# A change to a kernel

A Trainium2 kernel in raw Bass. Each change is traced through the code before it is run; then its result is given, and at the end why.

## The inputs

From the reference program:

~~~python
kernel_name = 'mk_prb_d2_jaxref_r8_78e25d'
~~~

The reference program's inputs, by name, type and shape:

~~~text
L0_attn_x: float32 [8, 256, 256]
L0_attn_Wq: float32 [256, 256]
L0_attn_Wk: float32 [256, 256]
L0_attn_Wv: float32 [256, 256]
L0_attn_Wo: float32 [256, 256]
L0_ffn_gate_w: float32 [8, 256]
L0_ffn_shared_wg: float32 [352, 256]
L0_ffn_shared_wu: float32 [352, 256]
L0_ffn_shared_wd: float32 [256, 352]
L0_ffn_exp_wg: float32 [8, 176, 256]
L0_ffn_exp_wu: float32 [8, 176, 256]
L0_ffn_exp_wd: float32 [8, 256, 176]
L1_attn_W_d_q: float32 [85, 256]
L1_attn_b_d_q: float32 [85]
L1_attn_q_norm_g: float32 [85]
L1_attn_q_norm_b: float32 [85]
L1_attn_W_u_q: float32 [256, 85]
L1_attn_b_u_q: float32 [256]
L1_attn_W_d_kv: float32 [136, 256]
L1_attn_b_d_kv: float32 [136]
L1_attn_kv_norm_g: float32 [128]
L1_attn_kv_norm_b: float32 [128]
L1_attn_W_u_kv: float32 [384, 128]
L1_attn_b_u_kv: float32 [384]
L1_attn_W_o: float32 [256, 256]
L1_attn_b_o: float32 [256]
L1_ffn_gate_W_packed: int32 [2048, 128]
L1_ffn_gate_scales: float32 [2048, 8]
L1_ffn_up_W_packed: int32 [2048, 128]
L1_ffn_up_scales: float32 [2048, 8]
L1_ffn_down_W_packed: int32 [256, 1024]
L1_ffn_down_scales: float32 [256, 64]
~~~

## The kernel

This version passes the check below. Parts that the changes do not touch are left out, as marked.

~~~python
from contextlib import ExitStack
import concourse.bass as bass
from concourse import mybir
F32 = mybir.dt.float32
F32R = mybir.dt.float32r
BF16 = mybir.dt.bfloat16
F16 = mybir.dt.float16
I32 = mybir.dt.int32
U16 = mybir.dt.uint16
U32 = mybir.dt.uint32
ALU = mybir.AluOpType
ACT = mybir.ActivationFunctionType
AX = mybir.AxisListType
P = 128
D = 256
KD = D // P
BATCHES, SEQ = 8, 256
TOKENS = BATCHES * SEQ
NT = 512
G = TOKENS // NT
EPS = 1e-5
E_FF, N_EXP, SH_FF = 176, 8, 352
T0 = 3
ST_M = [128, 128, SH_FF - 256]
SU_W = SH_FF + N_EXP
HALVES, HG = 2, 2
TT = HG * NT // P
TILES = 23
# ... lines 29 to 34 left out
DENOM = float(D) ** 0.5 / SEQ
MLP = 2048
T1 = MLP // P
H, DH, DN, DR = 16, 16, 8, 8
# ... lines 39 to 48 left out
COLS = 14
# ... lines 50 to 54 left out
O_E = O_SD + T0 * D
# ... lines 56 to 75 left out
QW = 512
NQ = 3 * MLP // QW
# ... lines 78 to 82 left out
NE = 4
def transformer_blocks(nc, xT, xtok, w0, wa, turn_w, biasc, biasv, cols, spread_c, bo, ones_c, ident_c, identb_c,
                       mask_c, ones_rows, route_c, qs4, x1s, w4s, xs0, xs1, ys0, ys1, out):
    ctx = ExitStack()
    with ctx:
        def sb(name, shape, dt, where=ctx):
            return where.enter_context(nc.sbuf_tensor(name, shape, dt))
        def sem(name):
            return ctx.enter_context(nc.semaphore(name))
# ... lines 92 to 95 left out
        lgt0 = sb("lgt0", [P, NT], F32, ct)
# ... lines 97 to 99 left out
        x = sb("x", [P, 2, KD, NT], F32)
# ... lines 101 to 109 left out
        xh1 = sb("xh1", [P, KD, NT], F32R, cx)
        xl1 = sb("xl1", [P, KD, NT], F32R, cx)
        cx.close()
        xc = sb("xc", [P, KD, NT], F32)
        cy = ExitStack()
        yl = sb("yl", [P, KD, SEQ], F32R, cy)
        cy.close()
        sq = sb("sq", [P, KD, NT], F32)
# ... lines 118 to 120 left out
        std = sb("std", [P, NT], F32)
        xh = sb("xh", [P, KD, NT], F32R)
        xl = sb("xl", [P, KD, NT], F32R)
        act = sb("act", [P, 2, NT], F32)
        hf = sb("hf", [P, 2, NT], F32)
        hh = sb("hh", [P, 2, NT], F32R)
        hl = sb("hl", [P, 2, NT], F32R)
        ce = ExitStack()
        hh2 = sb("hh2", [P, NT], F32R, ce)
        hl2 = sb("hl2", [P, NT], F32R, ce)
        ce.close()
        ex = sb("ex", [P, 2, NT], F32)
# ... lines 133 to 150 left out
        lgt1 = sb("lgt1", [P, NT], F32, c0)
# ... lines 152 to 155 left out
        vs = sb("vs", [P, 2, NT], F32, c0)
# ... lines 157 to 164 left out
        vfl = hf
# ... lines 166 to 172 left out
        bout = sb("bout", [P, KD], F32, c1)
# ... lines 174 to 184 left out
        qT = sb("qT", [P, H, SEQ], BF16, c1)
        kT = sb("kT", [P, H, SEQ], BF16, c1)
        mx = sb("mx", [P, 2, H], F32, c1)
        nm = sb("nm", [P, 2, 2, H], BF16, c1)
        mT = sb("mT", [P, SEQ], BF16, c1)
        spread = sb("spread", [P, P], F32R, c1)
        cth = sb("cth", [P, 2, SEQ], F32R, c1)
        ctl = sb("ctl", [P, 2, SEQ], F32R, c1)
        yh = ctl
        qp = sb("qp", [P, 3, KD, SEQ], BF16, c1)
        kp = sb("kp", [P, 3, KD, SEQ], BF16, c1)
        ph = sb("ph", [P, NP, NT], F16)
        pl = sb("pl", [P, NP, NT], F16)
# ... lines 198 to 200 left out
        qf = flat(sq)[:, 0:KD * SEQ].rearrange("p (m t) -> p m t", m=KD)
        c = flat(sq)[:, KD * NT - 2 * C_W:].rearrange("p (t n) -> p t n", t=2)
# ... lines 203 to 206 left out
        acc = ctx.enter_context(nc.psum_tensor("acc", [P, KD, NT], F32))
        ring = [ctx.enter_context(nc.psum_tensor(f"ring{i}", [P, NT], F32)) for i in range(4)]
        pm = ctx.enter_context(nc.psum_tensor("pm", [P, NT], F32))
        pv = ctx.enter_context(nc.psum_tensor("pv", [P, NT], F32))
        s_x = [sem(f"x_in{i}") for i in range(2)]
        s_tok = [sem(f"tokens_in{i}") for i in range(G)]
        s_ident = sem("identity_in")
        s_const = sem("constants_in")
        s_ones = sem("rows_of_ones")
        s_bc = sem("latent_biases_in")
        s_stage = [sem(f"weights_in{i}") for i in range(NS)]
        s_whi = sem("weights_hi")
        s_wlo = [sem(f"weights_split{i}") for i in range(2)]
        s_prep = sem("small_set_up")
        s_zero, s_fill = sem("zeros"), [sem(f"rows_cleared{i}") for i in range(2)]
        s_bx, s_sdx, s_rsx, s_xnn = map(sem, ("token_stats", "token_deviation", "token_inverse", "token_normed"))
        s_xt, s_xh0, s_xl0 = map(sem, ("tokens_turned", "tokens_hi", "tokens_split"))
# ... lines 224 to 229 stand in the diff
            sem, ("v_scaled", "kv", "kv_summed", "vhat", "vhat_hi", "vhat_split"))
        s_oproj = sem("vhat_used")
        s_up, s_lgt, s_lg, s_sig, s_rt, s_pfx = map(
            sem, ("up_ahead", "logit_rows", "logits", "scores", "route_steps", "counts"))
        s_disp = [sem(f"rows_out{i}") for i in range(2)]
        s_xs = [sem(f"rows_in{i}") for i in range(FLIGHT)]
        s_tx, s_xth, s_xtl = map(sem, ("rows_turned", "rows_hi", "rows_split"))
        s_egu, s_sil, s_eh, s_eth, s_hth, s_htl, s_ey, s_yo = map(
            sem, ("expert_gate_up", "expert_activated", "expert_gated", "expert_turned", "expert_hi", "expert_split",
                  "expert_down", "expert_rows"))
        s_yd = [sem(f"expert_rows_out{i}") for i in range(2)]
        s_gat = [sem(f"rows_back{i}") for i in range(4)]
        s_cw0, s_cw, s_cbt, s_cadd = map(sem, ("first_rows_weighted", "rows_weighted", "rows_back_turned",
                                               "routed_added"))
        s_gu, s_act, s_h, s_hh, s_hl, s_dn = map(
            sem, ("gate_up", "activated", "gated", "h_hi", "h_split", "h_used"))
        s_res = sem("residual")
        s_out = sem("stored")
        s_ws = [sem(f"codes_scales_in{i}") for i in range(2)]
        s_bits, s_sclh, s_scll, s_code, s_w4 = map(
# ... lines 250 to 252 left out
        s_cps, s_c, s_bn, s_cstd, s_crs, s_cn, s_ctr, s_ct, s_cth, s_ctl = map(
            sem, ("latents", "latents_biased", "latent_stats", "latent_deviation", "latent_inverse",
                  "latents_normed", "latents_turned", "latents_affine", "latents_hi", "latents_split"))
        s_qkv, s_vb, s_turnw, s_spread = map(sem, ("qkv", "v_biased", "rotary_in_weights", "spread_ready"))
        s_q0, s_qr, s_q1, s_q2 = map(sem, ("q_first", "q_rest", "q_second", "q_third"))
        s_k0, s_kr, s_k1, s_k2 = map(sem, ("k_first", "k_rest", "k_second", "k_third"))
        s_slot = [sem(f"slots_in{i}") for i in range(2)]
        s_s, s_mx, s_nm, s_mtr, s_mT = map(sem, ("score_bank", "score_max", "max_split", "max_turned", "max_in"))
# ... lines 261 to 263 left out
        s_sT, s_e, s_y, s_yst, s_yn = map(
            sem, ("score_bank_turned", "exponentials", "y_bank", "y_steps", "y_normed"))
        s_ytr, s_yh, s_yl, s_ao = map(sem, ("y_turned", "y_hi", "y_split", "y_used"))
        SETUP0, SETUP1 = 2, 2
        SLOTS = 16 * 12
        def xg(n):
            return x[:, n % 2, :, :]
        def exps(n):
            return act[:, n % NE, :] if n % NE < 2 else ex[:, n % NE - 2, :]
        def h_parts(n):
            i = (n % T0 - 1) % 3 if n < T0 * G else n % 2
            return (hh[:, i, :], hl[:, i, :]) if i < 2 else (hh2[:, :], hl2[:, :])
        def h_before(n):
            return n - 3 if n < T0 * G else n - 2
        def ln_bank(n):
            return acc[:, 0, :] if n <= G else ring[2][:, :]
# ... lines 280 to 283 left out
        def logit_part(u):
            rows = slice(ST_M[2], ST_M[2] + N_EXP)
# ... lines 286 to 327 left out
        gates = hf[:, :, :].rearrange("p a (b d) -> p (a b) d", d=D)
# ... lines 329 to 336 left out
        def turned_bank(q):
            return (ring[3][0:E_CH, 0:D], acc[0:E_CH, 1, 0:D])[q % 2]
        def back_bank(c):
            return (acc[:, 0, :] if c < 4 else ring[3])[:, c % 2 * D:(c % 2 + 1) * D]
        def x1_at(g):
            return x1s[:, :, g * NT:(g + 1) * NT]
# ... lines 343 to 356 left out
        def w0k(off, width, k, a, b):
            return slice(off + k * width + a, off + k * width + b)
# ... lines 359 to 381 left out
        def _(sp):
# ... lines 383 to 388 left out
            def x_in(n):
                src = xT[:, :, n * NT:(n + 1) * NT] if n < G else x1_at(n - G)
                sp.dma_start(xg(n), src).then_inc(s_x[n % 2], 16)
            def x1_out(g):
                sp.wait_ge(s_res, g + 1)
                if g:
                    sp.wait_ge(s_out, 16 * g)
                sp.dma_start(x1_at(g), xg(g)).then_inc(s_out, 16)
# ... lines 397 to 407 left out
            def w4_load(c):
                a, b, tile = W4_LOADS[c]
                sp.wait_ge(s_ey, TILES + tile)
                for n in range(a, b):
                    k = step_of(n)
                    sp.wait_ge(s_w4out[k % 2], 16 * (stored(k) + 1))
                for i, dst in enumerate((wh, wl)):
                    sp.dma_start(dst[:, a * QW:b * QW].rearrange("p (n c) -> p n c", c=QW).bitcast(F32),
                                 w4s[:, a:b, i, :]).then_inc(s_w4in[c], 16)
# ... lines 417 to 433 left out
            def small_in(i):
                t, src = ((bc[:, :], biasc.partition_broadcast(P)), (bv[:, :], biasv.partition_broadcast(P)),
                          (gb[:, :], cols), (bout[:, :], bo), (spreadf[:, :], spread_c),
# ... lines 437 to 461 left out
            sp.wait_ge(s_out, 16)
# ... lines 463 to 468 left out
            sp.wait_ge(s_out, 16 * 2)
# ... lines 470 to 472 left out
            sp.wait_ge(s_out, 16 * 3)
# ... lines 474 to 478 left out
            for q in range(HALVES * TILES):
# ... lines 480 to 495 left out
                if q == 4:
                    sp.wait_ge(s_out, 16 * G)
# ... lines 498 to 500 left out
                if q == TILES + 21:
                    w4_load(0)
# ... lines 503 to 506 left out
            w4_load(1)
# ... lines 508 to 511 left out
            def place(nb):
                for m in range(KD):
                    rows = slice(8 * m, 8 * m + 8)
                    def q_slots(part):
                        for i in Q_SLOTS[part]:
                            sp.dma_start(qT[i * DH:(i + 1) * DH, rows, :], qp[:, part, m, :]).then_inc(s_slot[m], 16)
                    def k_slots(part):
                        for i in K_SLOTS[part]:
                            sp.dma_start(kT[i * DH:(i + 1) * DH, rows, :], kp[:, part, m, :]).then_inc(s_slot[m], 16)
                    if nb:
                        sp.wait_ge(s_sT, 12 * nb - 6 + 6 * m)
                    sp.wait_ge(s_q0, 2 * nb + 2)
                    q_slots(0)
                    sp.wait_ge(s_k0, 2 * nb + 2)
                    k_slots(0)
                    sp.wait_ge(s_q1, nb + 1)
                    q_slots(1)
                    sp.wait_ge(s_k1, nb + 1)
                    k_slots(1)
                    sp.wait_ge(s_q2, nb + 1)
                    q_slots(2)
                    sp.wait_ge(s_k2, nb + 1)
# ... lines 534 to 549 stand in the diff
                w_hi, w_lo = lo_hi_w
                pe.matmul(o, w_hi, x_hi, start=first, stop=False, skip_group_check=True)
                pe.matmul(o, w_lo, x_hi, start=False, stop=False, skip_group_check=True)
                return pe.matmul(o, w_hi, x_lo, start=False, stop=last, skip_group_check=True)
            def ln_mean(n):
                m = n - G
                if n > G:
                    pe.wait_ge(s_xsum, m)
                    pe.wait_ge(s_act, T0 * G + (m - 1) * T1 + 10)
                    pe.matmul(ln_bank(n), ones[:, :], xsum, start=True, stop=True).then_inc(s_mean, 1)
                    return
                pe.wait_ge(s_cadd, 4)
                for k in range(KD):
                    mm = pe.matmul(ln_bank(n), ones[:, :], xg(n)[:, k, :], start=k == 0, stop=k == KD - 1)
                mm.then_inc(s_mean, 1)
            def ln_var(n):
# ... lines 566 to 595 left out
            def down(tile_no, col, rows, last, first=False):
                pe.wait_ge(s_hl, tile_no + 1)
                th, tl = h_parts(tile_no)
                for m in range(KD):
                    s = slice(col + m * P, col + (m + 1) * P)
                    mm = prod(acc[:, m, :], (wh[0:rows, s], wl[0:rows, s]), th[0:rows, :], tl[0:rows, :],
                              first, last)
                mm.then_inc(s_dn, 1)
            def turn_tokens(g):
# ... lines 605 to 607 left out
                elif g:
                    pe.wait_ge(s_res, g - 1)
                for k in range(KD):
                    for i in range(4):
                        mm = pe.transpose(acc[:, k, i * P:(i + 1) * P], tokens(g, i)[:, k * P:(k + 1) * P], identf[:, :])
# ... lines 613 to 645 left out
            def shared(g, t):
# ... lines 647 to 656 left out
                for o, off, width in ((ring[gate_bank(t)], O_SG, SH_FF), (up_bank(g, t), O_SU, SU_W)):
                    if t == T0 - 1:
                        rows = width - t * P
                    if o is pm:
                        continue
# ... lines 662 to 677 left out
            def attn_out(g):
                pe.wait_ge(s_vhl, 2 * g + 2)
                pe.wait_ge(s_xl0, KD * min(g + 2, G))
                for m in range(KD):
                    for k in range(KD):
                        s = w0k(O_O, D, k, m * P, (m + 1) * P)
                        mm = prod(acc[:, m, :], (wh[:, s], wl[:, s]), vhh[:, k, :], vhl[:, k, :], k == 0, False)
# ... lines 685 to 699 left out
            def expert_in(q, at):
# ... lines 701 to 705 left out
                for k in range(KD):
                    tok = slice(t * D + k * P, t * D + (k + 1) * P)
                    xi, xo = hh[:, pp % 2, tok], hl[:, pp % 2, tok]
                    cols = bass.ds(at + (O_E + k * 2 * E_FF), 2 * E_FF)
                    pe.matmul(o, xi, wh[:, cols], start=k == 0, stop=False, skip_group_check=True)
                    pe.matmul(o, xi, wl[:, cols], start=False, stop=False, skip_group_check=True)
                    mm = pe.matmul(o, xo, wh[:, cols], start=False, stop=k == KD - 1, skip_group_check=True)
                mm.then_inc(s_egu, 1)
            def turn_gated(q):
# ... lines 715 to 717 left out
                elif q:
                    pe.wait_ge(s_res, G)
# ... lines 720 to 723 left out
            def expert_out(q, at):
# ... lines 725 to 731 left out
                for c in range(2):
                    tok = slice(c * P, (c + 1) * P)
                    gi, go = hth[0:E_CH, q % 2, tok], htl[0:E_CH, q % 2, tok]
                    cols = bass.ds(at + (O_E + 4 * E_FF + c * D), D)
                    pe.matmul(o, gi, wh[0:E_CH, cols], start=c == 0, stop=False, skip_group_check=True)
                    pe.matmul(o, gi, wl[0:E_CH, cols], start=False, stop=False, skip_group_check=True)
                    mm = pe.matmul(o, go, wh[0:E_CH, cols], start=False, stop=c == 1, skip_group_check=True)
                mm.then_inc(s_ey, 1)
            def latents(nb):
# ... lines 741 to 743 left out
                for t in range(2):
                    tok = slice(hb * SEQ + t * P, hb * SEQ + (t + 1) * P)
# ... lines 746 to 795 left out
            at = [None] * HALVES * TILES
            pe.wait_ge(s_rt, ROUTE_STEPS)
            at[0] = expert_at(0)
            for q in range(HALVES * TILES):
                expert_in(q, at[q])
# ... lines 801 to 805 left out
                if q + 1 < HALVES * TILES:
                    if q + 1 == TILES:
                        pe.wait_ge(s_rt, ROUTE_STEPS * HALVES)
                    at[q + 1] = expert_at(q + 1)
# ... lines 810 to 825 left out
                if q >= 2:
                    expert_out(q - 2, at[q - 2])
            turn_gated(HALVES * TILES - 1)
            for q in (HALVES * TILES - 2, HALVES * TILES - 1):
                expert_out(q, at[q])
            def turn_latents(nb):
                pe.wait_ge(s_cn, 4 * (nb + 1))
                for t in range(2):
                    pe.transpose(ring[2][0:D_QR, t * P:(t + 1) * P], cn[:, t, 0:D_QR], identf[:, :])
                    mm = pe.transpose(ring[2][:, SEQ + t * P:SEQ + (t + 1) * P], cn[:, t, D_QR:], identf[:, :])
                mm.then_inc(s_ctr, 1)
            def up_q(nb):
                pe.wait_ge(s_ctl, 2 * nb + 2)
                for m in range(KD):
                    s = slice(A_UQ + m * P, A_UQ + (m + 1) * P)
                    mm = prod(ring[2][:, m * SEQ:(m + 1) * SEQ], (ah[0:D_Q, s], al[0:D_Q, s]), cth[0:D_Q, 0, :],
                              ctl[0:D_Q, 0, :], True, True)
                mm.then_inc(s_qkv, 1)
            def up_k(nb):
# ... lines 845 to 848 left out
                for m in range(KD):
                    s = slice(A_UKV + m * P, A_UKV + (m + 1) * P)
                    o = ring[3][:, m * SEQ:(m + 1) * SEQ]
# ... lines 852 to 856 left out
            def up_v(nb):
                pe.wait_ge(s_qr, 2 * nb + 2)
                off = A_UKV + D
                for t in range(2):
                    th, tl = cth[:, 1, t * P:(t + 1) * P], ctl[:, 1, t * P:(t + 1) * P]
                    o = ring[2][:, t * D:(t + 1) * D]
                    pe.matmul(o, th, ah[:, off:off + D], start=True, stop=False, skip_group_check=True)
                    pe.matmul(o, tl, ah[:, off:off + D], start=False, stop=False, skip_group_check=True)
                    mm = pe.matmul(o, th, al[:, off:off + D], start=False, stop=True, skip_group_check=True)
# ... lines 866 to 887 left out
            def on_diagonal(bank, heads, at, mask):
                blocks = bank[:, :].rearrange("p (n w) -> p n w", n=heads)[:, :, at:at + P]
# ... lines 890 to 900 left out
            def probs(nb, *fills):
                for f in fills:
# ... lines 903 to 912 left out
                    width = SEQ - kt * P
                    for n, h in enumerate(heads):
                        o = ring[f % 2][:, n * width:(n + 1) * width]
                        pe.matmul(o, kT[0:SLOT + 2, h, kt * P:(kt + 1) * P], qT[0:SLOT + 2, h, kt * P:SEQ], start=n == 0,
                                  stop=False, skip_group_check=True)
                    on_diagonal(ring[f % 2], len(heads), 0, maskk).then_inc(s_sT, 1)
            def values(nb, hg):
                n = 4 * nb + hg
                pe.wait_ge(s_pha, 2 * n + 2)
                pe.wait_ge(s_phd, n + 1)
                pe.wait_ge(s_plp, 2 * n + 2)
                pe.wait_ge(s_pld, n + 1)
                if hg == 0:
                    pe.wait_ge(s_mT, nb + 1)
                    pe.wait_ge(s_kr, 2 * (nb + 2 - nb % 2))
                    pe.wait_ge(s_vsp, 4 * (nb + 1))
                else:
                    pe.wait_ge(s_yst, 2 * n - 1)
                bank = ring[3]
                for i in range(2):
                    for hn in range(4):
                        o = bank[:, (4 * i + hn) * 51:(4 * i + hn + 1) * 51]
                        for kt in range(i + 1):
                            if kt == 0:
                                slot, col = (3 * n + hn // 2) % NP, (hn % 2) * SEQ + i * P
                            else:
                                slot, col = (3 * n + 2) % NP, hn * P
                            vv = v3[:, kt, 4 * hg + hn, :, :].rearrange("p s d -> p (s d)")
                            pe.matmul(o, ph[:, slot, col:col + P], vv, start=kt == 0, stop=False,
                                      skip_group_check=True)
                            mm = pe.matmul(o, pl[:, slot, col:col + P], vv, start=False, stop=kt == i,
                                           skip_group_check=True)
                mm.then_inc(s_y, 1)
            def turn_y(nb):
                pe.wait_ge(s_yn, 4 * nb + 4)
                for m in range(KD):
                    for i in range(2):
                        mm = pe.transpose(ring[3][:, m * SEQ + i * P:m * SEQ + (i + 1) * P],
                                          y[:, i, 8 * m:8 * m + 8, :].rearrange("p h d -> p (h d)"), identf[:, :])
                mm.then_inc(s_ytr, 1)
            def project(nb):
                g, hb = nb // 2, nb % 2
                pe.wait_ge(s_yl, nb + 1)
                for m in range(KD):
                    for k in range(KD):
# ... lines 958 to 963 stand in the diff
                for k in range(KD):
                    c = gate_up_at(t, half, k)
                    mm = prod(bank[:, :], (wh[:, c:c + P], wl[:, c:c + P]), xh[:, k, :], xl[:, k, :], k == 0,
                              k == KD - 1)
                return mm
            for g in range(G):
                b0, b1 = 2 * g, 2 * g + 1
                def gate1(t):
                    n = T0 * G + g * T1 + t
                    if g == 0 and t == 0:
                        pe.wait_ge(s_w4, 2 * (step_of(5) + 1))
                    elif g == 0 and t % 4 == 0:
                        pe.wait_ge(s_w4in[t // 4 - 1], 32)
                    if g == 0 and t == 4:
                        pe.wait_ge(s_w4, 4 * NQ)
                    if g == 0 and t == 0:
# ... lines 980 to 993 left out
                def down1(t):
                    if t == 0:
                        pe.wait_ge(s_res, G + g)
# ... lines 997 to 1036 left out
                up_q(b1)
                up1(6)
                down1(5)
                up_k(b1)
                gate1(7)
                probs(b0, 0, 1)
                up_v(b1)
                up1(7)
                probs(b0, 2, 3)
                down1(6)
                probs(b0, 4, 5)
                gate1(8)
                probs(b0, 6, 7)
                values(b0, 0)
                up1(8)
                probs(b0, 8, 9)
# ... lines 1053 to 1062 stand in the diff
                turn_y(b0)
                gate1(10)
                scores(b1, 4, 5)
                up1(10)
                project(b0)
                scores(b1, 6, 7)
                down1(9)
                if g < G - 1:
                    ln_mean(G + g + 1)
                scores(b1, 8, 9)
                gate1(11)
                scores(b1, 10, 11)
                up1(11)
                turn_max(b1)
                down1(10)
                if g < G - 1:
                    ln_var(G + g + 1)
                gate1(12)
                up1(12)
                gate1(13)
                down1(11)
                probs(b1, 0, 1)
                up1(13)
                if g < G - 1:
                    ln_wide(G + g + 1)
                probs(b1, 2, 3)
                down1(12)
                probs(b1, 4, 5)
                gate1(14)
                probs(b1, 6, 7)
                values(b1, 0)
                up1(14)
                probs(b1, 8, 9)
# ... lines 1096 to 1111 stand in the diff
        def _(a):
            def ln_square(n):
                a.wait_ge(s_xc, n - G + 1)
                a.activation(sq[:, :, :], xc[:, :, :], ACT.Square).then_inc(s_sq, 1)
            def ln_std(n):
                a.wait_ge(s_var, n - G + 1)
                a.activation(lnc[:, 0, :], ln_bank(n)[:, 0:4], ACT.Sqrt, bias=epsb[:, :]).then_inc(s_std, 1)
            def ln_hi(n):
                a.wait_ge(s_xn, n - G + 1)
                if n == G:
                    a.wait_ge(s_tx, HALVES * PAIRS - 2)
                a.wait_ge(s_gu, T0 * G + T1 * (n - G))
                a.activation(xh[:, :, :], xc[:, :, :], ACT.Copy).then_inc(s_xh, 1)
            def weights(*which):
                for n in which:
                    a.wait_ge(s_stage[n % NS], 16 * (n // NS + 1))
# ... lines 1128 to 1140 left out
            def split_h(n, rows):
                a.wait_ge(s_h, n + 1)
                if n >= 3:
                    a.wait_ge(s_dn, h_before(n) + 1)
                if n < T0 * G and n % T0 == 1:
                    a.wait_ge(s_oproj, n // T0 + 1)
                a.activation(h_parts(n)[0][0:rows, :], hf[0:rows, n % 2, :], ACT.Copy).then_inc(s_hh, 1)
# ... lines 1148 to 1150 left out
            def tokens_hi(g):
                for k in range(KD):
# ... lines 1153 to 1155 left out
                    a.activation(x_parts(g)[0][:, k, :], acc[:, k, :], ACT.Copy).then_inc(s_xh0, 1)
            def logit_rows(g):
                rows = slice(ST_M[2], ST_M[2] + N_EXP)
# ... lines 1159 to 1216 left out
            for g in range(G):
# ... lines 1218 to 1231 left out
                for t in range(T0):
# ... lines 1233 to 1239 left out
                    if t:
                        split_h(n - 1, ST_M[t - 1])
                    if g < 2:
                        weights(*(((5,), (6,), (7,)), ((10,), (11,), ()))[g][t])
                    if t == T0 - 1:
                        split_h(n, ST_M[t])
# ... lines 1246 to 1283 left out
            def affine_latents(nb):
# ... lines 1285 to 1287 left out
                for w, rows in ((0, D_QR), (1, P)):
                    a.activation(ctf[0:rows, w, :], ring[2][0:rows, w * SEQ:(w + 1) * SEQ], ACT.Identity,
# ... lines 1290 to 1293 left out
            def q_first(nb):
# ... lines 1295 to 1300 left out
                for m in range(KD):
                    a.activation(qp[:, 0, m, :], ring[2][:, m * SEQ:(m + 1) * SEQ], ACT.Identity,
# ... lines 1303 to 1306 left out
            def k_first(nb):
                a.wait_ge(s_qkv, 3 * nb + 2)
                for m in range(KD):
                    a.activation(kp[:, 0, m, :], ring[3][:, m * SEQ:(m + 1) * SEQ], ACT.Identity,
# ... lines 1311 to 1314 left out
            def activate1(n):
                a.wait_ge(s_gate, n - T0 * G + 1)
                a.wait_ge(s_hl, n - 1)
                bank = ring[2] if second_gate((n - T0 * G) % T1) else pm
                a.activation(hf[:, n % 2, :], bank[:, :], ACT.Gelu_apprx_tanh).then_inc(s_act, 1)
            def place_max(nb):
                a.wait_ge(s_mtr, nb + 1)
                a.activation(mT[0:2 * H, :], ring[3][:, :].bitcast(BF16)[0:2 * H, 0:SEQ], ACT.Copy).then_inc(s_mT, 1)
# ... lines 1323 to 1325 left out
            def exponentials(nb, f):
                n = 12 * nb + f
                a.wait_ge(s_sT, n + 1)
                last = n - NE
                if last >= 0 and last % 3 == 2:
                    a.wait_ge(s_pld, last // 3 + 1)
                elif last >= 0:
                    a.wait_ge(s_plp, 2 * (last // 3) + last % 3 + 1)
# ... lines 1334 to 1341 left out
            def y_hi(nb):
                a.wait_ge(s_ytr, nb + 1)
                if nb >= 1:
                    a.wait_ge(s_ao, nb)
                a.activation(yh[:, :, :], ring[3][:, :].rearrange("p (k t) -> p k t", k=KD), ACT.Copy).then_inc(s_yh, 1)
            for g in range(G):
# ... lines 1348 to 1350 left out
                hi = lambda t: split_h(tile(t), P)
# ... lines 1352 to 1363 left out
                if g == 0:
                    a.wait_ge(s_const, 16 * 9)
                    a.wait_ge(s_res, G)
# ... lines 1367 to 1448 left out
        def _(pool):
            def low(dst, src, hi):
                return pool.tensor_tensor(dst, src, hi.bitcast(F32), ALU.subtract)
            def split_h(n, rows):
                pool.wait_ge(s_hh, n + 1)
                th, tl = h_parts(n)
                low(tl[0:rows, :], hf[0:rows, n % 2, :], th[0:rows, :]).then_inc(s_hl, 1)
# ... lines 1456 to 1459 left out
            def w4_parts(k):
# ... lines 1461 to 1463 left out
                at = unit_of(k) * QW
                if in_place(k):
                    pool.wait_ge(s_dn, T0 * G)
                    if at + QW > O_E + E_COLS:
                        pool.wait_ge(s_ey, TILES + 2 * N_EXP)
                    elif at + QW > O_E:
                        pool.wait_ge(s_ey, TILES + N_EXP)
                    hi, lo = wh[:, at:at + QW], wl[:, at:at + QW]
# ... lines 1472 to 1508 left out
            split_h(0, ST_M[0])
            weights(5)
            split_h(1, ST_M[1])
            split_h(2, ST_M[2])
            weights(7, 9)
            split_h(3, ST_M[0])
            split_h(4, ST_M[1])
            split_h(5, ST_M[2])
            rows_out_to(0, 0, 1, 2, 3)
            split_h(6, ST_M[0])
            rows_out_to(0, 4)
            split_h(7, ST_M[1])
            split_h(8, ST_M[2])
# ... lines 1522 to 1527 left out
            split_h(9, ST_M[0])
            w4_parts(2)
            split_h(10, ST_M[1])
            split_h(11, ST_M[2])
# ... lines 1532 to 1552 left out
            pool.wait_ge(s_res, G)
# ... lines 1554 to 1571 left out
            def add_halves(n):
# ... lines 1573 to 1575 left out
                pool.tensor_tensor(xsum, xg(n)[:, 0, :], xg(n)[:, 1, :], ALU.add).then_inc(s_xsum, 1)
            def add_squares(n):
                pool.wait_ge(s_sq, n - G + 1)
                pool.tensor_tensor(sq[:, 0, :], sq[:, 0, :], sq[:, 1, :], ALU.add).then_inc(s_sqsum, 1)
            for g in range(G):
                n0 = T0 * G + g * T1
# ... lines 1582 to 1593 left out
                for t in range(4):
                    if t == 3:
                        split_values(b0)
                    split_h(n0 + t, P)
                    for c in more[t]:
                        rows_back(c)
                for t in range(4, 6):
                    split_h(n0 + t, P)
                split_h(n0 + 6, P)
                if g < G - 1:
                    add_halves(G + g + 1)
                if g == 0:
                    for done in s_w4out:
                        pool.wait_ge(done, 16 * STORES)
                probs_lo(b0, 0, 1)
                split_h(n0 + 7, P)
                probs_lo(b0, 3, 4, 6, 7, 9, 10)
                split_h(n0 + 8, P)
                split_h(n0 + 9, P)
                split_values(b1)
                split_h(n0 + 10, P)
                if g < G - 1:
                    add_squares(G + g + 1)
                for t in range(11, 13):
                    split_h(n0 + t, P)
                probs_lo(b1, 0, 1)
# ... lines 1620 to 1626 stand in the diff
                return v.tensor_tensor(dst, src, hi.bitcast(F32), ALU.subtract)
            def ln_centre(n):
                v.wait_ge(s_cadd, 4 * (n - G + 1))
                v.wait_ge(s_mean, n - G + 1)
                if n == G:
                    v.wait_ge(s_gu, T0 * G)
                mean = ln_bank(n).unsqueeze(1).to_broadcast([P, KD, NT])
                v.tensor_tensor(xc[:, :, :], xg(n), mean, ALU.subtract).then_inc(s_xc, 1)
            def ln_inverse(n):
                v.wait_ge(s_std, n - G + 1)
                if n > G:
                    v.wait_ge(s_wide, n - G)
                v.reciprocal(lnc[:, 1, :], lnc[:, 0, :]).then_inc(s_rstd, 1)
            def ln_scale(n):
                v.wait_ge(s_wide, n - G + 1)
                v.tensor_tensor(xc[:, :, :], xc[:, :, :], ln_bank(n).unsqueeze(1).to_broadcast([P, KD, NT]),
                                ALU.mult).then_inc(s_xn, 1)
            def ln_lo(n):
                v.wait_ge(s_xh, n - G + 1)
                sub(xl[:, :, :], xc[:, :, :], xh[:, :, :]).then_inc(s_xl, 1)
            def weights(*which):
                for n in which:
                    v.wait_ge(s_whi, n + 1)
                    sub(pieces[n][2], staged(n), pieces[n][1]).then_inc(s_wlo[0], 1)
# ... lines 1651 to 1666 left out
            def tokens_lo(g):
                hi, lo = x_parts(g)
                for k in range(KD):
                    v.wait_ge(s_xh0, KD * g + k + 1)
                    sub(lo[:, k, :], acc[:, k, :], hi[:, k, :]).then_inc(s_xl0, 1)
# ... lines 1672 to 1675 left out
            def choose(h, a):
# ... lines 1677 to 1683 left out
                else:
                    v.wait_ge(s_rt, n - 1)
                    v.scalar_tensor_tensor(out=ie(score), in0=first, scalar=-2.0, in1=ie(rt[:, 0, :]), op0=ALU.mult,
                                           op1=ALU.add).then_inc(s_rt, 1)
# ... lines 1688 to 1698 left out
            def shares(h):
                r = ROUTE_STEPS * h
                v.wait_ge(s_rt, r + 11)
                v.tensor_tensor(rs[:, 0, :], pick[:, 0, :], pick[:, 1, :], ALU.add).then_inc(s_rt, 1)
                v.scalar_tensor_tensor(out=total[:, 0, :], in0=best[:, 1, :], scalar=1e-20, in1=best[:, 0, :],
                                       op0=ALU.add, op1=ALU.add).then_inc(s_rt, 1)
# ... lines 1705 to 1710 left out
            def offsets(h):
# ... lines 1712 to 1717 left out
                v.tensor_tensor_scan(incl, rc[:, R_MASK:R_MASK + n], tot, 0.0, ALU.mult, ALU.add).then_inc(s_rt, 1)
                v.wait_ge(s_rt, r + 17)
                v.tensor_scalar(size, ei(incl)[:, :, TT - 1], ROUND, None, ALU.add).then_inc(s_rt, 1)
# ... lines 1721 to 1726 left out
                v.tensor_tensor_scan(end, unit[:, :].to_broadcast([P, N_EXP]), sizes[:, :], 0.0, ALU.mult,
                                     ALU.add).then_inc(s_rt, 1)
                v.wait_ge(s_rt, r + 21)
                v.tensor_tensor(base, end, sizes[:, :], ALU.subtract).then_inc(s_rt, 1)
            def positions(h):
# ... lines 1732 to 1735 left out
                v.tensor_tensor(dest, dest, count_bank(h)[:, 0:n], ALU.add).then_inc(s_rt, 1)
                v.wait_ge(s_rt, r + 24)
                v.tensor_tensor(ei(rt[:, 3, :]), ei(dest), over_i(base), ALU.add).then_inc(s_rt, 1)
# ... lines 1739 to 1742 left out
                v.tensor_reduce(place_f[:, :, :], rt[:, 1:3, :].rearrange("p a (e i) -> p a i e", i=TT), AX.X,
                                ALU.add).then_inc(s_rt, 1)
                v.wait_ge(s_rt, r + 27)
                v.tensor_copy(slot[:, h, :, :], place_f[:, :, :]).then_inc(s_rt, 1)
            def owners(h):
# ... lines 1748 to 1752 left out
                v.tensor_reduce(rt[0:1, 3, 0:24], past, AX.X, ALU.add).then_inc(s_rt, 1)
# ... lines 1754 to 1756 left out
            def attention(g, m):
# ... lines 1758 to 1760 left out
                if g and m == 0:
                    v.wait_ge(s_hl, T0 * g)
                v.tensor_tensor(vfl[:, m, :], ring[(1, 0)[m]][:, :], vs[:, m, :], ALU.mult).then_inc(s_kv, 1)
                v.wait_ge(s_kv, n + 1)
                for b in range(NT // SEQ):
                    cols = slice(b * SEQ, (b + 1) * SEQ)
                    v.tensor_tensor_scan(kvt[:, m, cols], unit[:, :].to_broadcast([P, SEQ]), vfl[:, m, cols], 0.0,
                                         ALU.mult, ALU.add).then_inc(s_scan, 1)
# ... lines 1769 to 1771 left out
            def vhat_lo(g, m):
                v.wait_ge(s_vh, 2 * g + m + 1)
                v.wait_ge(s_vhh, 2 * g + m + 1)
                sub(vhl[:, m, :], vfl[:, m, :], vhh[:, m, :]).then_inc(s_vhl, 1)
            def residual(g):
                v.wait_ge(s_dn, T0 * (g + 1))
                v.wait_ge(s_x[g % 2], 16 * (g // 2 + 1))
                v.tensor_tensor(xg(g), xg(g), acc[:, :, :], ALU.add).then_inc(s_res, 1)
            def rows_lo(pp):
                v.wait_ge(s_xth, pp + 1)
                n = pair_tiles(pp) * D
                sub(hl[:, pp % 2, 0:n], ring[2][:, 0:n], hh[:, pp % 2, 0:n]).then_inc(s_xtl, 1)
# ... lines 1784 to 1789 left out
            def gated_lo(q):
                v.wait_ge(s_hth, q + 1)
                sub(htl[0:E_CH, q % 2, :], turned_bank(q), hth[0:E_CH, q % 2, :]).then_inc(
                    s_htl, 1)
            def weigh_rows(c):
# ... lines 1795 to 1797 left out
                v.scalar_tensor_tensor(out=rows[:, 1, :], in0=rows[:, 1, :], scalar=share[:, h, 1, i:i + 1],
                                       in1=rows[:, 0, :], op0=ALU.mult, op1=ALU.add).then_inc(s_cw, 1)
            def add_rows(c):
# ... lines 1801 to 1803 left out
                to = xg(n)[:, :, i * P:(i + 1) * P]
                v.tensor_tensor(to, to, back_bank(c).rearrange("p (k t) -> p k t", k=KD),
                                ALU.add).then_inc(s_cadd, 1)
            def turn_weights():
# ... lines 1808 to 1814 left out
                v.tensor_tensor(own, own, part(0), ALU.add).then_inc(s_turnw, 1)
# ... lines 1816 to 1832 left out
            def gated(n, bank, rows):
# ... lines 1834 to 1836 left out
                if n >= 2:
                    v.wait_ge(s_hl, n - 1)
                v.tensor_tensor(hf[0:rows, n % 2, :], act[0:rows, n % 2, :], bank[0:rows, :],
# ... lines 1840 to 1901 left out
            seg = (slice(0, D_Q), slice(D_QR, D_QR + D_KV))
            def bias_latents(nb):
# ... lines 1904 to 1907 left out
                v.tensor_tensor(c[:, :, :], ring[2][:, :].rearrange("p (t n) -> p t n", t=2)[:, :, 0:C_W], both(bc[:, :]),
                                ALU.add).then_inc(s_c, 1)
# ... lines 1910 to 1957 left out
            v.wait_ge(s_res, G)
            def gated1(n):
                v.wait_ge(s_act, n + 1)
                v.wait_ge(s_gu, n + 1)
                v.tensor_tensor(hf[:, n % 2, :], hf[:, n % 2, :], pv[:, :], ALU.mult).then_inc(s_h, 1)
# ... lines 1963 to 1972 left out
            def latents_lo(nb):
                for w, rows in ((0, D_QR), (1, P)):
                    v.wait_ge(s_cth, 2 * nb + w + 1)
                    sub(ctl[0:rows, w, :], ctf[0:rows, w, :], cth[0:rows, w, :]).then_inc(s_ctl, 1)
            tiles = lambda bank: bank[:, :].rearrange("p (t n) -> p t n", t=2)
            both = lambda ap: ap.unsqueeze(1).to_broadcast([P, 2, ap.shape[1]])
            def turn_bias():
# ... lines 1980 to 1983 left out
                v.tensor_tensor(bqc[:, 0, :], bqc[:, 0, :], bqc[:, 1, :], ALU.add).then_inc(s_turnw, 1)
            def q_rest(nb):
                v.wait_ge(s_q0, 2 * nb + 2)
                for m in range(KD):
                    v.scalar_tensor_tensor(out=qf[:, m, :], in0=ring[2][:, m * SEQ:(m + 1) * SEQ],
                                           scalar=bqc[:, 0, m:m + 1], in1=qp[:, 0, m, :], op0=ALU.add,
# ... lines 1990 to 1993 left out
            def k_rest(nb):
                v.wait_ge(s_k0, 2 * nb + 2)
                for m in range(KD):
                    v.scalar_tensor_tensor(out=kf[:, m, :], in0=ring[3][:, m * SEQ:(m + 1) * SEQ],
                                           scalar=gb[:, C_BK + m:C_BK + m + 1], in1=kp[:, 0, m, :], op0=ALU.add,
# ... lines 1999 to 2002 left out
            def bias_v(nb):
# ... lines 2004 to 2006 left out
                v.tensor_tensor(vf.rearrange("p t h d -> p t (h d)"), tiles(ring[2]), both(bv[:, :]),
                                ALU.add).then_inc(s_vb, 1)
# ... lines 2009 to 2023 left out
            def normalize(nb, hg):
                n = 4 * nb + hg
                v.wait_ge(s_y, n + 1)
                if n >= 1:
                    v.wait_ge(s_yn, n)
                bank = ring[3][:, 0:8 * 51].rearrange("p (x s d) -> p x d s", x=8, s=3)
                v.tensor_reduce(ys[:, :, :], bank, AX.X, ALU.add).then_inc(s_yst, 1)
                v.wait_ge(s_yst, 2 * n + 1)
                v.reciprocal(yr[:, :], ys[:, :, DH]).then_inc(s_yst, 1)
                v.wait_ge(s_yst, 2 * n + 2)
                v.tensor_tensor(y[:, :, 4 * hg:4 * hg + 4, :],
                                ys[:, :, 0:DH].rearrange("p (i h) d -> p i h d", i=2),
                                yr[:, :].rearrange("p (i h) -> p i h", i=2).unsqueeze(3).to_broadcast([P, 2, 4, DH]),
                                ALU.mult).then_inc(s_yn, 1)
# ... lines 2038 to 2047 left out
            def y_lo(nb):
                v.wait_ge(s_yh, nb + 1)
                if nb >= 1:
                    v.wait_ge(s_ao, nb)
                sub(yl[:, :, :], ring[3][:, :].rearrange("p (k t) -> p k t", k=KD), yh[:, :, :]).then_inc(s_yl, 1)
            for g in range(G):
# ... lines 2054 to 2097 left out
                maxima(b0, 10, 11)
                split_max(b0)
                q_rest(b1)
                tile1(6)
                q_third(b1)
                k_rest(b1)
                bias_v(b1)
                if g == 0:
                    for done in s_w4out:
                        v.wait_ge(done, 16 * STORES)
                probs_hi(b0, 0)
                tile1(7)
                probs_lo(b0, 0)
                k_third(b1)
                probs_hi(b0, 1)
                probs_lo(b0, 1)
# ... lines 2114 to 2121 stand in the diff
                normalize(b0, 3)
                tile1(9)
                maxima(b1, 0, 1, 2, 3)
                y_lo(b0)
                maxima(b1, 4, 5)
                tile1(10)
                maxima(b1, 6, 7)
                if g < G - 1:
                    v.wait_ge(s_vsp, 8 * (g + 1))
                    v.wait_ge(s_ao, 2 * g + 1)
                    ln_centre(G + g + 1)
                maxima(b1, 8, 9, 10, 11)
                split_max(b1)
                tile1(11)
                tile1(12)
                if g < G - 1:
                    ln_inverse(G + g + 1)
                    ln_scale(G + g + 1)
                probs_hi(b1, 0)
                tile1(13)
                probs_lo(b1, 0)
                probs_hi(b1, 1)
                probs_lo(b1, 1)
# ... lines 2145 to 2152 stand in the diff
                normalize(b1, 3)
# ... lines 2154 to 2170 stand in the diff
    f = np.float32
    perm = np.concatenate([np.arange(0, D, 2), np.arange(1, D, 2)])
    def rows2(w):
        return w.reshape(P, KD, -1)
    def tiles(w, n):
        full = np.zeros((n * P, w.shape[1]), f)
        full[:w.shape[0]] = w
        return full.reshape(n, P, -1).transpose(1, 0, 2)
    flat = lambda parts: np.ascontiguousarray(np.concatenate([p.reshape(P, -1) for p in parts], 1))
    def expert(e):
        gate_up = rows2(np.concatenate([a["L0_ffn_exp_wg"][e].T, a["L0_ffn_exp_wu"][e].T], 1))
        down = np.zeros((P, 2, D), f)
        down[:E_CH] = a["L0_ffn_exp_wd"][e].T[:, perm].reshape(2, E_CH, D).transpose(1, 0, 2)
        return [gate_up, down]
    w0 = flat([rows2(a["L0_attn_Wq"].T), rows2(a["L0_attn_Wk"].T), rows2(a["L0_attn_Wv"].T),
               tiles(a["L0_attn_Wo"].T[:, perm], KD),
# ... lines 2187 to 2196 left out
    for m in range(KD):
        to, rows = slice(m * P, m * P + H // KD * DN), kv[8 * m:8 * m + 8, :DN].T.ravel()
# ... lines 2199 to 2202 left out
    values = kv[:, DN:].ravel()
    order_q = np.arange(D).reshape(KD, H // KD, DH).transpose(0, 2, 1).ravel()
    wa = flat([rows2(dn), tiles(a["L1_attn_W_u_q"].T[:, order_q], 1), tiles(keys, 1), tiles(up_kv[:, values], 1),
# ... lines 2206 to 2215 left out
    cols = np.zeros((P, COLS), f)
    cols[:D_Q, 0], cols[:D_Q, 1] = a["L1_attn_q_norm_g"], a["L1_attn_q_norm_b"]
    cols[:, 2], cols[:, 3] = a["L1_attn_kv_norm_g"], a["L1_attn_kv_norm_b"]
    cols[D_Q:D_QR, 0] = 1
    cols[:, C_BK:C_BK + KD] = keys_b.reshape(KD, P).T
    for i, r in enumerate((a["L1_attn_b_u_q"], a["L1_attn_b_u_q"][other], cos, sin)):
        cols[:, C_BQ + KD * i:C_BQ + KD * (i + 1)] = r[order_q].reshape(KD, P).T
# ... lines 2223 to 2240 left out
    return {
        "xT": a["L0_attn_x"].reshape(TOKENS, P, KD).transpose(1, 2, 0), "xtok": xtok, "w0": w0,
        "wa": wa, "turn_w": turn_w.reshape(P, 3 * D), "biasc": np.concatenate([a["L1_attn_b_d_q"], a["L1_attn_b_d_kv"][D_KV:], a["L1_attn_b_d_kv"][:D_KV]]),
        "biasv": a["L1_attn_b_u_kv"][values], "spread_c": spread.reshape(P, P), "cols": cols, "bo": a["L1_attn_b_o"].reshape(P, KD),
        "ones_c": np.full((P, P), 1.0 / D, f), "ident_c": np.eye(P, dtype=f),
        "identb_c": bf16(np.eye(P, dtype=f)), "mask_c": bf16(masks), "route_c": route_c,
        "ones_rows": bf16(np.ones((2, H * SEQ), f)).reshape(2, H, SEQ),
        "qs4": np.stack([q4.astype(np.int32), np.ascontiguousarray(s4, f).view(np.int32)], 2),
    }
def kernel(**inputs):
# ... lines 2251 to 2267 left out
    return np.ascontiguousarray(o.transpose(2, 0, 1)).reshape(BATCHES, SEQ, D)
~~~

## The check

Each version is built for the chip and then run in the instruction-level simulator with its race detector on. The run must end, and the outputs must be finite and agree with the reference within bounds. A version can fail by a data race, a semaphore race, a deadlock, NaN or inf, wrong values, a read of memory that it has not written, or a refusal by the build. The simulator fills memory that was never written with NaN and refuses most reads of bytes that still belong to an earlier tile.

## Change 1, to the kernel above

~~~diff
--- before.py
+++ after.py
@@ -224,6 +224,7 @@
         s_mean, s_xc, s_sq, s_var, s_std = map(sem, ("mean", "centred", "squares", "variance", "deviation"))
         s_rstd, s_xn, s_xh, s_xl = map(sem, ("inverse_deviation", "normed", "normed_hi", "normed_split"))
         s_wide = sem("inverse_on_all_partitions")
+        s_half, s_ao0 = map(sem, ("last_group_first_half_added", "last_projection_first_half"))
         s_xsum, s_sqsum = map(sem, ("feature_halves_added", "square_halves_added"))
         s_v, s_k, s_q = map(sem, ("v_product", "k_product", "q_product"))
         s_vs, s_kv, s_scan, s_vh, s_vhh, s_vhl = map(
@@ -534,16 +535,23 @@
                     k_slots(2)
             for n in range(G, 2 * G + 1):
                 if n > G:
+                    if n == 2 * G:
+                        at = (G - 1) * NT
+                        sp.wait_ge(s_half, 1)
+                        sp.dma_start(out[:, 0, at:], xg(n - 1)[:, 0, :]).then_inc(s_out, 16)
+                        sp.wait_ge(s_res, n)
+                        sp.dma_start(out[:, 1, at:], xg(n - 1)[:, 1, :]).then_inc(s_out, 16)
+                        sp.wait_ge(s_out, 16 * (n + 1))
+                        continue
                     sp.wait_ge(s_res, n)
                     sp.dma_start(out[:, :, (n - 1 - G) * NT:(n - G) * NT], xg(n - 1)).then_inc(s_out, 16)
                     sp.wait_ge(s_out, 16 * n)
                     if n + 1 < 2 * G:
                         x_in(n + 1)
-                if n < 2 * G:
-                    place(2 * (n - G))
-                    if n == G:
-                        w4_load(2)
-                    place(2 * (n - G) + 1)
+                place(2 * (n - G))
+                if n == G:
+                    w4_load(2)
+                place(2 * (n - G) + 1)
         @block.tensor
         def _(pe):
             def prod(o, lo_hi_w, x_hi, x_lo, first, last):
@@ -958,6 +966,8 @@
                         s = w0k(A_O, D, k, m * P, (m + 1) * P)
                         mm = prod(acc[:, m, hb * SEQ:(hb + 1) * SEQ], (ah[:, s], al[:, s]), yh[:, k, :],
                                   yl[:, k, :], False, False)
+                    if nb == BATCHES - 1 and m == 0:
+                        mm.then_inc(s_ao0, 1)
                 mm.then_inc(s_ao, 1)
             def half1(g, t, half):
                 bank = pv if half else ring[2] if second_gate(t) else pm
@@ -1053,10 +1063,10 @@
                 values(b0, 1)
                 probs(b0, 10, 11)
                 down1(7)
+                values(b0, 2)
                 gate1(9)
-                values(b0, 2)
+                values(b0, 3)
                 up1(9)
-                values(b0, 3)
                 scores(b1, 0, 1)
                 down1(8)
                 scores(b1, 2, 3)
@@ -1096,16 +1106,16 @@
                 values(b1, 1)
                 probs(b1, 10, 11)
                 down1(13)
+                values(b1, 2)
                 gate1(15)
-                values(b1, 2)
+                values(b1, 3)
                 up1(15)
-                values(b1, 3)
                 down1(14)
+                turn_y(b1)
                 if g < G - 1:
                     normed(G + g + 1)
                     pe.wait_ge(s_act, T0 * G + (g + 1) * T1)
                     latents(b1 + 1)
-                turn_y(b1)
                 down1(15)
                 project(b1)
         @block.scalar
@@ -1620,7 +1630,8 @@
                 split_h(n0 + 13, P)
                 probs_lo(b1, 3, 4, 6, 7, 9, 10)
                 split_h(n0 + 14, P)
-                split_h(n0 + 15, P)
+                if g < G - 1:
+                    split_h(n0 + 15, P)
         @block.vector
         def _(v):
             def sub(dst, src, hi):
@@ -2114,8 +2125,8 @@
                 normalize(b0, 0)
                 probs_hi(b0, 2)
                 probs_lo(b0, 2)
+                normalize(b0, 1)
                 probs_hi(b0, 3)
-                normalize(b0, 1)
                 probs_lo(b0, 3)
                 normalize(b0, 2)
                 tile1(8)
@@ -2145,8 +2156,8 @@
                 normalize(b1, 0)
                 probs_hi(b1, 2)
                 probs_lo(b1, 2)
+                normalize(b1, 1)
                 probs_hi(b1, 3)
-                normalize(b1, 1)
                 probs_lo(b1, 3)
                 normalize(b1, 2)
                 tile1(14)
@@ -2154,17 +2165,30 @@
                 tile1(15)
                 if g < G - 1:
                     ln_lo(G + g + 1)
+                else:
+                    n = T0 * G + MLP // P * G - 1
+                    v.wait_ge(s_hh, n + 1)
+                    v.wait_ge(s_hl, n)
+                    th, tl = h_parts(n)
+                    sub(tl[:, :], hf[:, n % 2, :], th[:, :]).then_inc(s_hl, 1)
                 y_lo(b1)
                 if g < G - 1:
                     bias_latents(b1 + 1)
                     latent_stats(b1 + 1)
                     latent_spread(b1 + 1)
                 v.wait_ge(s_dn, T0 * G + T1 * (g + 1))
-                v.wait_ge(s_ao, b1 + 1)
-                for j in range(KD):
-                    last = v.scalar_tensor_tensor(out=xg(g)[:, j, :], in0=acc[:, j, :], scalar=bout[:, j:j + 1],
+                def add_out(j):
+                    return v.scalar_tensor_tensor(out=xg(g)[:, j, :], in0=acc[:, j, :], scalar=bout[:, j:j + 1],
                                                   in1=xg(g)[:, j, :], op0=ALU.add, op1=ALU.add)
-                last.then_inc(s_res, 1)
+                if g < G - 1:
+                    v.wait_ge(s_ao, b1 + 1)
+                    add_out(0)
+                    add_out(1).then_inc(s_res, 1)
+                else:
+                    v.wait_ge(s_ao0, 1)
+                    add_out(0).then_inc(s_half, 1)
+                    v.wait_ge(s_ao, b1 + 1)
+                    add_out(1).then_inc(s_res, 1)
 def _layouts(i):
     import numpy as np
     a = {k: np.asarray(v) for k, v in i.items()}
~~~

### Trace

1. Hunks in order.
 - `s_half, s_ao0`: two new semaphores.
 - SP tail: for `n == 2 * G`, two DMAs from `xg(n - 1)` into `out`, waits on s_half, s_res and s_out; the guard around `place` becomes `continue`.
 - PE `project`: s_ao0 on the last matmul of m=0 for batch 7; bank acc[:,0].
 - PE: values(b0,2) and values(b0,3) move ahead of gate1(9) and up1(9); bank ring[3].
 - PE: the same for b1 around gate1(15) and up1(15); turn_y(b1) moves ahead of normed/latents.
 - Pool: split_h(n0+15) is dropped in the last group.
 - Vector: normalize(·,1) moves ahead of probs_hi(·,3), twice.
 - Vector tail: the last split is done there, and `add_out` runs per half in the last group.

2. SP tail counts. G=4, so n runs 4..8. At n=4 nothing is stored; place(0), w4_load(2), place(1) run. At n=5, 6, 7 one store each, waiting s_out 80, 96, 112: four x1_out stores give 64, so these totals agree. At n=8 two stores add 32, giving 144, and the code waits `16 * (n + 1)` = 144. Both DMAs share s_out in flight, and the Trainium skill's DMA page warns that an intermediate value then proves nothing; the only wait here is for the full total, so it is sound. `continue` keeps place(8) from running. Closed.

3. Shapes and ordering of the two stores. `at` = 1536, `out[:, 0, 1536:]` is [128,512], and xg(7)[:,0,:] is [128,512] in SBUF slot 1. The first store waits s_half 1, incremented by add_out(0), the writer of exactly those bytes. The second waits s_res 8: four layer-0 residuals plus four here, the last on add_out(1). While the first store reads feature half 0, Vector writes half 1: disjoint bytes. Closed.

4. Can add_out(0) collide with project(7) in PSUM? acc is [P,2,512] F32, so each m is one 2 KiB bank. add_out(0) reads acc[:,0,:] after `v.wait_ge(s_ao0, 1)`, attached to the last matmul of m=0, k=1. PE then writes only acc[:,1,256:512], another bank. The TensorE page of the Trainium skill says matmuls complete in program order, so every earlier down1 and project(6) write to bank 0 is complete too; s_dn 12+64=76 is also waited. add_out(1) waits s_ao 8. Project(7) is the last PE work. Closed by the s_ao0 wait.

5. The moved last split. n = 12 + 16*4 - 1 = 75, and Pool's dropped index is n0+15 = 60+15 = 75. h_parts(75) takes i = 75 % 2 = 1, so hh[:,1,:] and hl[:,1,:]; hf slot is 1.
 - th: written by ACT, covered by `v.wait_ge(s_hh, n + 1)` = 76.
 - hf: written by Vector gated1(75); ACT's split_h waits s_h 76 first, so s_hh 76 orders that same-engine read after the write's completion.
 - hl[:,1]: last reader is down1 of tile 73; ACT waited s_dn h_before(75)+1 = 74 before its increment, so the write-after-read holds transitively.
 The operands are all SBUF F32/F32R from partition 0, the same form as Vector's `sub` call in `ln_lo`. Closed.

6. Does s_hl now have two incrementers that race? Pool supplies 1..75; Vector waits `s_hl` 75 before issuing its increment to 76. A wait for 75 or less cannot be met by Vector's increment, and 76 only by it. PE down1(15) waits 76. No ambiguity.

7. Deadlock in the last group's tail? Vector: tile1(15), wait s_hh 76, sub, y_lo(7). ACT's split of 75 needs s_h from tile1(15) and s_dn 74 from down1(13); both precede. y_hi(7) needs s_ytr 8, from turn_y(7), which PE issues after down1(14), needing s_hl 75 from Pool's split_h(74). ACT's order of split 75 and y_hi is left out, but neither of the two waits on the other: turn_y(7) precedes down1(15) on PE. Either order drains. Closed.

8. values(b0,2) earlier. With b0=0, n=2: it waits s_pha 6, s_phd 3, s_plp 6, s_pld 3, and s_yst 3.
 - s_yst 3 is the reduce of normalize(0,1), whose s_y 2 comes from values(0,1), earlier on PE.
 - Vector order is now normalize(0), hi(2), lo(2), normalize(1), hi(3), lo(3), normalize(2), tile1(8), normalize(3). So s_yst 3 no longer depends on probs_hi(3), that is on exponential banks 9 and 10.
 - Pool's probs_lo 6 and 7 follow split_h(n0+7); its tile1(7) is ahead of all Vector probs work.
 PE no longer depends on gate1(9) here. ring[3] protection is the s_yst wait itself.

9. values(0,3): waits s_yst 5, the reduce of normalize(0,2), whose s_y 3 was given by values(0,2). Between them gate1(9) runs. Vector needs hi(3) and lo(3) before normalize(2); exponentials 9–11 need s_sT from probs(0; 8,9) and probs(0; 10,11), already issued. tile1(8) needs s_gu of up1(8), earlier. up1(9) follows; it writes pv, read by tile1(8), which does not depend on values(0,3). No cycle in the printed lines.
 Could ACT place activate1(9) ahead of exponential bank 8, so that values(0,2) starves? ACT's schedule is left out; that order would close a cycle, and nothing printed shows it.

10. The b1 copy, g=3, b1=7: values(7,2), n=30, waits s_yst 59 = reduce of normalize(7,1); then gate1(15), values(7,3) waiting 61, up1(15), down1(14). tile1(14) stands after normalize(7,2) and before normalize(7,3). Its inputs gate1(14) and up1(14) precede on PE. Same result.

11. Did normalize between hi(3) and lo(3) serve as spacing for a same-engine read? After the change hi(3) and lo(3) are adjacent, and the Vector page says the DRAIN alone does not make that safe. Bodies are left out, but hi(1), lo(1) and hi(2), lo(2) are adjacent calls in a version that passes, with the same functions, so adjacency alone is likely no fault. normalize itself waits `s_y`, `s_yn` n and its own s_yst steps, with no reliance on hi(3). Closed.

12. turn_y(b1) earlier, g<3. It waits s_yn 4*b1+4, which needs values(b1,3), earlier on PE, and tile1(14). It writes ring[3], whose last reader is normalize(b1,3), covered by the wait. Bias_latents reads ring[2] after latents, so the swap does not put the two in one printed bank. y_hi then writes yh, which is ctl; y_lo writes yl. Latents_lo(b1+1) writes ctl only after bias_latents, behind y_lo in Vector's queue, an order the change leaves alone. normed's body is left out; turn_y waits on nothing normed or latents produces, so the move adds no cycle.

13. Semaphore and space: two more semaphores against the 256 on the core, of which some are reserved, no SBUF growth. `add_out` is defined each trip and used at once with that trip's g; the removed `last` has no other printed use.

14. Weighing. No fault follows from the printed lines. The riskiest new access is Vector's read of acc[:,0,:] while PE writes acc[:,1,:], closed by `v.wait_ge(s_ao0, 1)` and separate banks. The remaining risk is a slot cycle through ACT's unprinted order around values(b,2). The forecast is a pass.

Verdict before the run: it passes the check (chance of passing: 87 in 100).

### Result

The version passed the check.

## Why change 1 passed

A near version failed with a data race:

~~~text
PsumBankConflict: PSUM bank conflict (core 0): PE WRITE(acc) and the earlier DVE READ(acc) both use PSUM bank 0, partitions 0-31, and nothing orders them: the earlier instruction is DVE instruction #954 and engine PE is only synchronized with DVE instructions through #953.
[cut]
~~~

From that version to this one:

~~~diff
--- before.py
+++ after.py
@@ -225,5 +225,5 @@
         s_rstd, s_xn, s_xh, s_xl = map(sem, ("inverse_deviation", "normed", "normed_hi", "normed_split"))
         s_wide = sem("inverse_on_all_partitions")
-        s_half = sem("last_group_first_batch_added")
+        s_half, s_ao0 = map(sem, ("last_group_first_half_added", "last_projection_first_half"))
         s_xsum, s_sqsum = map(sem, ("feature_halves_added", "square_halves_added"))
         s_v, s_k, s_q = map(sem, ("v_product", "k_product", "q_product"))
@@ -539,7 +539,7 @@
                         at = (G - 1) * NT
                         sp.wait_ge(s_half, 1)
-                        sp.dma_start(out[:, :, at:at + SEQ], xg(n - 1)[:, :, 0:SEQ]).then_inc(s_out, 16)
+                        sp.dma_start(out[:, 0, at:], xg(n - 1)[:, 0, :]).then_inc(s_out, 16)
                         sp.wait_ge(s_res, n)
-                        sp.dma_start(out[:, :, at + SEQ:], xg(n - 1)[:, :, SEQ:]).then_inc(s_out, 16)
+                        sp.dma_start(out[:, 1, at:], xg(n - 1)[:, 1, :]).then_inc(s_out, 16)
                         sp.wait_ge(s_out, 16 * (n + 1))
                         continue
@@ -967,4 +967,6 @@
                         mm = prod(acc[:, m, hb * SEQ:(hb + 1) * SEQ], (ah[:, s], al[:, s]), yh[:, k, :],
                                   yl[:, k, :], False, False)
+                    if nb == BATCHES - 1 and m == 0:
+                        mm.then_inc(s_ao0, 1)
                 mm.then_inc(s_ao, 1)
             def half1(g, t, half):
@@ -2176,17 +2178,16 @@
                     latent_spread(b1 + 1)
                 v.wait_ge(s_dn, T0 * G + T1 * (g + 1))
-                def add_out(cols):
-                    for j in range(KD):
-                        last = v.scalar_tensor_tensor(out=xg(g)[:, j, cols], in0=acc[:, j, cols],
-                                                      scalar=bout[:, j:j + 1], in1=xg(g)[:, j, cols],
-                                                      op0=ALU.add, op1=ALU.add)
-                    return last
+                def add_out(j):
+                    return v.scalar_tensor_tensor(out=xg(g)[:, j, :], in0=acc[:, j, :], scalar=bout[:, j:j + 1],
+                                                  in1=xg(g)[:, j, :], op0=ALU.add, op1=ALU.add)
                 if g < G - 1:
                     v.wait_ge(s_ao, b1 + 1)
-                    add_out(slice(0, NT)).then_inc(s_res, 1)
+                    add_out(0)
+                    add_out(1).then_inc(s_res, 1)
                 else:
-                    add_out(slice(0, SEQ)).then_inc(s_half, 1)
+                    v.wait_ge(s_ao0, 1)
+                    add_out(0).then_inc(s_half, 1)
                     v.wait_ge(s_ao, b1 + 1)
-                    add_out(slice(SEQ, NT)).then_inc(s_res, 1)
+                    add_out(1).then_inc(s_res, 1)
 def _layouts(i):
     import numpy as np
~~~

The place most likely to break is Vector's early read of `acc` while PE still runs `project(7)`. `acc` is [P, 2, 512] F32, so each `m` fills one 2 KiB bank. `add_out(0)` reads only `acc[:, 0, :]`, after `v.wait_ge(s_ao0, 1)`. That semaphore is raised by the last matmul of `m == 0` in batch 7, and after it PE writes only `acc[:, 1, 256:512]`, the other bank. `add_out(1)` waits `s_ao` 8.

The near version split by token columns instead. Its first `add_out(slice(0, SEQ))` waited only for `s_dn` 76 and read columns 0 to 255 of both banks, while `project(7)` wrote columns 256 to 511 of the same banks. The bytes are disjoint, but the message names bank 0, partitions 0-31, a PE write and an earlier DVE read that "nothing orders". The instruction numbers are not tied to printed lines, but the order fits: `project(7)` waits `s_yl` 8 from `y_lo(b1)`, and the first `add_out` is the next Vector compute instruction after it. The second `add_out` waits `s_ao` 8, after PE's last write, and the diff changes no other read of `acc` in the last group, so the read is in the first `add_out`.

The rule is in both the message and the Trainium skill's PSUM page: two engines must be kept apart by bank and quadrant, not by address. The new split by `m` puts the boundary between the halves on a bank boundary.

On a chip. No chip run of this version is shown, and a pass in the simulator leaves that open.

The trace in hindsight. Step 4 decided it: separate banks for each `m`, and `s_ao0` on the last `m == 0` matmul. Its numbers recount: `s_dn` 12+64=76, `s_ao` 8.

Step 8 is false in "its tile1(7) is ahead of all Vector probs work": `probs_hi(b0, 0)` stands before `tile1(7)` in Vector's queue. Its main point holds: `values(0,2)` reads slots 6 to 8 (modulo `NP`), and `s_yst` 3 no longer stands behind `probs_hi(b0, 3)`.

Steps 7, 9, 11 and 12 rest partly on left-out bodies or ACT's unprinted order. The pass settles the deadlock doubt of steps 9 and 14 in the simulator only.

To carry over. When a PSUM result is read in parts while TensorE still writes the rest, check that the split falls on a bank (or quadrant) boundary and that a wait covers the last matmul into the part read; disjoint columns of one bank are not enough.
